# A change to a kernel

A Trainium2 kernel in raw Bass. Each change is traced through the code before it is run; then its result is given, and at the end why.

## The inputs

From the reference program:

~~~python
kernel_name = 'mk_recurrent_d1_jaxref_r4_b70172'
_drawn_inputs = setup_inputs
def setup_inputs(seed: int=0):
    np.random.seed(seed)
    _w = jnp.asarray
    def _L0_attn_setup():
        import jax, jax.numpy as jnp
        import numpy as np
        NUM_HEADS = 16
        key = jax.random.key(seed)
        ks = jax.random.split(key, 11)
        B, S, D = (4, 256, 256)
        M = 128
        hd = D // NUM_HEADS
        s = 0.02
        return {'x': jax.random.normal(ks[0], (B, S, D), jnp.float32), 'Wq': jax.random.normal(ks[1], (D, D), jnp.float32) * s, 'bq': jax.random.normal(ks[2], (D,), jnp.float32) * s, 'Wk': jax.random.normal(ks[3], (D, D), jnp.float32) * s, 'bk': jax.random.normal(ks[4], (D,), jnp.float32) * s, 'Wv': jax.random.normal(ks[5], (D, D), jnp.float32) * s, 'bv': jax.random.normal(ks[6], (D,), jnp.float32) * s, 'Wo': jax.random.normal(ks[7], (D, D), jnp.float32) * s, 'bo': jax.random.normal(ks[8], (D,), jnp.float32) * s, 'rel_k': jax.random.normal(ks[9], (2 * M + 1, hd), jnp.float32), 'rel_v': jax.random.normal(ks[10], (2 * M + 1, hd), jnp.float32)}
    _L0_attn_in = _L0_attn_setup()
    def _L0_ffn_setup():
        import jax, jax.numpy as jnp
        import numpy as np
        D = 256
        H = 1024
        E = 8
        B, N = (2, 512)
        key = jax.random.key(seed)
        ks = jax.random.split(key, 5)
        x = jax.random.normal(ks[0], (B, N, D), dtype=jnp.float32)
        W1 = jax.random.normal(ks[1], (E, D, H), dtype=jnp.float32) / np.sqrt(D)
        W2 = jax.random.normal(ks[2], (E, H, D), dtype=jnp.float32) / np.sqrt(H)
        Wg = jax.random.normal(ks[3], (D, E), dtype=jnp.float32) / np.sqrt(D)
        bg = jax.random.normal(ks[4], (E,), dtype=jnp.float32) * 0.01
        return {'x': x, 'W1': W1, 'W2': W2, 'Wg': Wg, 'bg': bg}
    _L0_ffn_in = _L0_ffn_setup()
    _d = {'L0_attn_x': _L0_attn_in['x'], 'L0_attn_Wq': _L0_attn_in['Wq'], 'L0_attn_bq': _L0_attn_in['bq'], 'L0_attn_Wk': _L0_attn_in['Wk'], 'L0_attn_bk': _L0_attn_in['bk'], 'L0_attn_Wv': _L0_attn_in['Wv'], 'L0_attn_bv': _L0_attn_in['bv'], 'L0_attn_Wo': _L0_attn_in['Wo'], 'L0_attn_bo': _L0_attn_in['bo'], 'L0_attn_rel_k': _L0_attn_in['rel_k'], 'L0_attn_rel_v': _L0_attn_in['rel_v'], 'L0_ffn_W1': _L0_ffn_in['W1'], 'L0_ffn_W2': _L0_ffn_in['W2'], 'L0_ffn_Wg': _L0_ffn_in['Wg'], 'L0_ffn_bg': _L0_ffn_in['bg']}
    _x0 = _d['L0_attn_x']
    _d['L0_attn_x'] = jax.random.normal(jax.random.fold_in(jax.random.key(seed), 1), (2, 2048, 256), dtype=_x0.dtype)
    del _x0
    return _d
def setup_inputs(seed=0):
    import zlib
    import numpy as np
    out = dict(_drawn_inputs(seed))
    spreads = {}
    factors = {'L0_attn_Wq': 4.998,
     'L0_attn_bq': 8.0,
     'L0_attn_Wk': 8.0,
     'L0_attn_bk': 64.0,
     'L0_attn_Wv': 8.0,
     'L0_attn_bv': 25.07,
     'L0_attn_bo': 7.984,
     'L0_attn_rel_k': 4.4,
     'L0_ffn_bg': 7.518}
    for name, (base, spread) in spreads.items():
        noise = np.random.default_rng([zlib.crc32(name.encode()), seed]).standard_normal(out[name].shape)
        drawn = base * np.exp(spread * noise) if base else spread * noise
        out[name] = jnp.asarray(drawn.astype(out[name].dtype))
    for name, factor in factors.items():
        out[name] = (out[name] * factor).astype(out[name].dtype)
    return out
~~~

## The kernel

This version passes the check below. Parts that the changes do not touch are left out, as marked.

~~~python
from contextlib import ExitStack
import concourse.bass as bass
from concourse import mybir
F32 = mybir.dt.float32
BF16 = mybir.dt.bfloat16
I32 = mybir.dt.int32
ALU = mybir.AluOpType
ACT = mybir.ActivationFunctionType
AX_X = mybir.AxisListType.X
P = 128
B, S, D = 2, 2048, 256
HEADS, HD = 16, 16
NBH = HEADS * B
NB = S // P
TILES = B * S // P
DC = D // P
M = 128
NE, FF = 8, 1024
FC = FF // P
XT = TILES + NE - 1
RING = 3
OUT_ROWS = (TILES + RING) * P
# ... lines 23 to 28 stand in the diff
ROWS = sum(RUNS) * HD
SHIFTS = 6
ALLROWS = ROWS + SHIFTS
BAND = 3 * P
RELS = 2 * M + 1
WIN = 4 * P
NEARW = 2 * M
CH = 4
# ... lines 37 to 43 stand in the diff
    out = []
    for b in blocks:
        if out and out[-1][0] + out[-1][1] == b:
# ... lines 47 to 50 left out
def wait(eng, sem, value):
    if not (isinstance(value, int) and value <= 0):
        eng.wait_ge(sem, value)
def chain(eng, sem):
    count = [0]
    def link(ins):
        count[0] += 1
        ins.then_inc(sem, 1)
        eng.wait_ge(sem, count[0])
    return link
def project(nc, io, dram, con, lg_all, pos_i, expert_i):
# ... lines 62 to 65 left out
    CTOK = CT * P
    HALF = HEADS // DC
    FIRST, REST = slice(0, QT), slice(QT, TILES)
    STACK_COUNT = 16 * 2 * TERMS
    with ExitStack() as ctx:
        def sb(name, shape, dt):
            return ctx.enter_context(nc.sbuf_tensor(name, shape, dt))
        def sem(name):
            return ctx.enter_context(nc.semaphore(name))
# ... lines 75 to 93 left out
        tp = [ctx.enter_context(nc.psum_tensor(f"tp{i}", [P, 512], F32)) for i in range(2)]
        pq = [ctx.enter_context(nc.psum_tensor(f"pq{i}", [P, 512], F32)) for i in range(2)]
        pv = [ctx.enter_context(nc.psum_tensor(f"pv{i}", [P, 512], F32)) for i in range(2)]
# ... lines 97 to 100 left out
        before = sb("before", [P, P], BF16)
# ... lines 102 to 112 left out
        first = sb("first", [P, NE], F32)
# ... lines 114 to 130 left out
        ident_set = sem("ident_set")
# ... lines 132 to 150 left out
        def stacks_out(eng, of, c, half):
            tab, which = ((dram["q_terms"], (0, 1, 2)), (dram["k_terms"], (2, 1, 0)))[of]
            for u in (2 * of, 2 * of + 1):
                eng.wait_ge(split_done, c * 4 + u + 1)
                for slot in range(TERMS):
                    dst = tab[HALF * (u % 2):HALF * (u % 2 + 1), slot * HD:(slot + 1) * HD, bass.ds(c * CTOK, CTOK)]
                    eng.dma_start(dst, terms[half][u][:, which[slot], :]).then_inc(stacked[of][half], 16)
        with nc.Block() as block:
            @block.sync
            def _(sp):
# ... lines 161 to 180 left out
                with sp.Fori(1, PAIRS) as pair_i:
                    c0 = pair_i * 2
# ... lines 183 to 250 left out
                def normalise(c, half, out_count):
                    wait(dve, tr_mm, c * CT - CT)
                    wait(dve, xn_out[half], out_count)
                    for k in range(CT):
                        t = c * CT + k
                        v.tensor_scalar(xn[half][:, k, :], x_all[:, bass.ds(t, 1), :].rearrange("p t d -> p (t d)"), mean[:, bass.ds(t, 1)],
                                        rstd[:, bass.ds(t, 1)], ALU.subtract, ALU.mult).then_inc(xn_ready, 1)
# ... lines 258 to 342 left out
            def _(act):
# ... lines 344 to 346 left out
                def turn(c, half):
                    wait(act, vg_mm, c * CT - CT)
                    for k in range(CT):
                        act.wait_ge(tr_mm, c * CT + k + 1)
                        nc.scalar.activation(xT[half][:, :, k * P:(k + 1) * P], tp[k % 2][:, 0:D].rearrange("p (c m) -> p c m", c=DC),
                                             ACT.Copy).then_inc(xT_evac, 1)
                def bias(c, half, stack_count, follow=True):
                    for of in range(2):
                        wait(act, stacked[of][half], stack_count)
                    for u in range(4):
# ... lines 357 to 359 left out
                        nc.scalar.activation(terms[half][u][:, 0, :], pq[u % 2][:, :], ACT.Identity, bias=b).then_inc(qk_evac, 1)
                        if u > 0 and follow:
                            second(c, half, u - 1)
                def second(c, half, u):
                    act.wait_ge(rest_ready, c * 4 + u + 1)
                    nc.scalar.activation(terms[half][u][:, 1, :], qf[half][u][:, :], ACT.Copy).then_inc(second_ready, 1)
# ... lines 366 to 374 left out
                with act.Fori(1, PAIRS) as pair_i:
                    c0 = pair_i * 2
# ... lines 377 to 384 left out
            def _(pe):
                def turn(c, half):
                    for k in range(CT):
                        pe.wait_ge(xn_ready, c * CT + k + 1)
                        wait(pe, xT_evac, c * CT + k - 1)
                        for d in range(DC):
                            mm = nc.tensor.transpose(tp[k % 2][:, d * P:(d + 1) * P], xn[half][:, k, d * P:(d + 1) * P], con["ident"][:, :])
                        mm.then_inc(tr_mm, 1)
                def queries_keys(c, half):
                    pe.wait_ge(xT_evac, c * CT + CT)
                    for u in range(4):
                        w = wq if u < 2 else wk
                        wait(pe, qk_evac, c * 4 + u - 1)
                        for d in range(DC):
                            mm = nc.tensor.matmul(pq[u % 2][:, :], w[:, d, (u % 2) * P:(u % 2 + 1) * P], xT[half][:, d, :],
                                                  start=(d == 0), stop=(d == DC - 1))
                        mm.then_inc(qk_mm, 1)
                def values(c, half):
                    for k in range(CT):
                        wait(pe, vg_evac, c * CT + k - 1)
                        for d in range(DC):
                            mm = nc.tensor.matmul(pv[k % 2][:, 0:D + NE], xT[half][:, d, k * P:(k + 1) * P], wvg[:, d, :],
                                                  start=(d == 0), stop=(d == DC - 1))
                        mm.then_inc(vg_mm, 1)
# ... lines 409 to 414 left out
                with pe.Fori(1, PAIRS) as pair_i:
                    c0 = pair_i * 2
# ... lines 417 to 429 left out
def attend(nc, io, dram, con, pos_i, slots, attn):
    with ExitStack() as ctx:
        def sb(name, shape, dt):
            return ctx.enter_context(nc.sbuf_tensor(name, shape, dt))
        def sem(name):
            return ctx.enter_context(nc.semaphore(name))
        def two(name, shape, dt):
            return [sb(f"{name}{i}", shape, dt) for i in range(2)]
        q_front = two("q_front", [ROWS, S], BF16)
        k_front = two("k_front", [ROWS, S], BF16)
        q_back = two("q_back", [ALLROWS, S], BF16)
        k_left = two("k_left", [ALLROWS, S], BF16)
        k_right = two("k_right", [ALLROWS, S], BF16)
        rel = two("rel", [P, CH, WIN], F32)
        band = two("band", [P, NB, BAND], F32)
        pwin = two("pwin", [P, CH, NEARW], F32)
        pwin_T = sb("pwin_T", [P, 2, S], F32)
        left_T = sb("left_T", [P, NB, P], F32)
        left_mask = sb("left_mask", [P, P], BF16)
        probs_T = two("probs_T", [P, S], F32)
        v_far = [two(f"v_far{k}", [P, NB, 32], F32) for k in range(2)]
        rv_ends = sb("rv_ends", [P, 2, HD], F32)
        rv_win = sb("rv_win", [P, 2, 32], F32)
        rv_left = sb("rv_left", [P, 32], F32)
# ... lines 454 to 461 stand in the diff
        shT = sb("shT", [P, CH, 32], BF16)
        rden = sb("rden", [P, NB], F32)
        zero = sb("zero", [P, CH, 2], F32)
        empty = sb("empty", [P, XT, 2], I32)
# ... lines 466 to 478 stand in the diff
        qf_in = [sem(f"qf_in{i}") for i in range(2)]
        kf_in = [sem(f"kf_in{i}") for i in range(2)]
        back_in = [sem(f"back_in{i}") for i in range(2)]
        v_in = sem("v_in")
        v_built = sem("v_built")
        s1_mm = sem("s1_mm")
        s1_used = sem("s1_used")
        r_mm = sem("r_mm")
        r_evac = sem("r_evac")
        ends_done = sem("ends_done")
        sides_done = sem("sides_done")
        rel_out = [sem(f"rel_out{r}") for r in range(4)]
# ... lines 491 to 497 stand in the diff
        rows_link = sem("rows_link")
        rows_copied = sem("rows_copied")
        band_ready = sem("band_ready")
        prob_out = [sem(f"prob_out{r}") for r in range(4)]
        win_in = [sem(f"win_in{i}") for i in range(2)]
# ... lines 503 to 505 left out
        bandT_mm = sem("bandT_mm")
        bandT_evac = sem("bandT_evac")
        winT_mm = sem("winT_mm")
        winT_evac = sem("winT_evac")
        left_ready = sem("left_ready")
        near_pv = sem("near_pv")
        all_pv = sem("all_pv")
# ... lines 513 to 519 stand in the diff
        x_copied = sem("x_copied")
        slots_in = sem("slots_in")
        class Step:
            def __init__(self, hb, off):
                self.dn, self.s = divmod(off, NB)
                self.hb = hb
                self.par = self.dn % 2
                self.head = hb + self.dn // 2
                self.n = hb * 2 + self.dn
                self.r, self.g = divmod(self.s, CH)
                self.valid = not isinstance(hb, int) or 0 <= self.n < NBH
            def count(self, per, more):
                return self.sum(2 * per, self.dn * per + more)
            def count2(self, per, more):
                return self.sum(per, self.dn // 2 * per + more)
            def sum(self, per, more):
                return self.hb * per + more if more else (self.hb - 1) * per + per
# ... lines 537 to 540 left out
        def loop(step):
            for hb in range(HEADS):
                for off in range(-NB if at_start(hb) else 0, 2 * NB + (LAG_O if at_end(hb) else 0)):
                    step(hb, off)
        def pieces(j, g, gap_right, gap_left):
            blocks = range(CH * g, CH * g + CH)
            sel = dict(right=[i for i in blocks if i <= j - gap_right], left=[i for i in blocks if i >= j + gap_left])
            return [(kind, (at[0] - CH * g) * P, (at[-1] + 1 - CH * g) * P) for kind, at in sel.items() if at]
        def far_pieces(j, g):
# ... lines 550 to 559 stand in the diff
                def step(hb, off):
                    if at_start(hb) and off == 1 - NB:
                        sp.dma_start(rv_ends[:, 0, :], io["rel_v"][0, :].partition_broadcast(P)).then_inc(const_in, 16)
                        sp.dma_start(rv_ends[:, 1, :], io["rel_v"][2 * M, :].partition_broadcast(P)).then_inc(const_in, 16)
                        sp.wait_ge(const_set, 1)
                        sp.dma_start(rv_win[:, 0, 0:HD], io["rel_v"][0:M, :]).then_inc(const_in, 16)
                        sp.dma_start(rv_win[:, 1, 0:HD], io["rel_v"][M:2 * M, :]).then_inc(const_in, 16)
                        sp.wait_ge(const_set, CONSTS + 3)
                    if off % NB == 0:
                        x = Step(hb, off + NB)
                        if x.valid:
                            wait(sp, s1_mm, x.count(64, -64))
                            load_stack(q_front[x.par], q_tab, 0, x, qf_in[x.par])
                            load_stack(k_front[x.par], k_tab, 1, x, kf_in[x.par])
                    if off % NB == 2:
# ... lines 575 to 580 left out
                    if off % NB == 4:
                        x = Step(hb, off)
                        if x.valid:
                            wait(sp, near_pv, x.count(2, -2))
                            wait(sp, v_built, x.count(1, 0))
# ... lines 586 to 594 left out
                    if y.valid:
                        sp.wait_ge(band_ready, y.count(16, 4 * y.r + 4))
                        wait(sp, win_in[y.r % 2], y.count(32, 16 * (y.r // 2 + 1) - 32))
                        sp.dma_start(dram["band_p"][y.par, 4 * y.r:4 * y.r + 4].rearrange("s p w -> p s w"),
                                     band[y.par][:, 4 * y.r:4 * y.r + 4, :]).then_inc(prob_out[y.r], 16)
                    x = Step(hb, off + LAG_R - 7)
                    r = x.r
                    if x.valid:
                        sp.wait_ge(rel_out[r], x.count(16, 16))
                        wait(sp, bandT_mm, x.count(16, min(4 * r + 5, NB) - 32))
                        wait(sp, prob_out[r], x.count(16, -16))
                        s0, s1 = 4 * r + (r == 0), 4 * r + 4 - (r == 3)
                        sp.dma_start(band[x.par][:, s0:s1, :], sheared(dram["rel"], x.par, s0, s1 - s0, WIN, WIN - 1, P, BAND)).then_inc(rel_in[x.par][r], 16)
                        if r == 0:
                            sp.dma_start(band[x.par][:, 0, P:BAND], sheared(dram["rel"], x.par, 0, 1, WIN, WIN - 1, 2 * P, BAND - P)[:, 0, :]).then_inc(rel_in[x.par][r], 16)
                        if r == 3:
                            sp.dma_start(band[x.par][:, NB - 1, 0:BAND - P], sheared(dram["rel"], x.par, NB - 1, 1, WIN, WIN - 1, P, BAND - P)[:, 0, :]).then_inc(rel_in[x.par][r], 16)
                    z = Step(hb, off - 13)
                    if z.valid:
                        sp.wait_ge(prob_out[z.r], z.count(16, 16))
                        wait(sp, winT_mm, z.count(16, 4 * z.r + 4 - 8))
                        sp.dma_start(pwin[z.r % 2][:, :, :], sheared(dram["band_p"], z.par, 4 * z.r, 4, BAND, BAND + 1, 0, NEARW)).then_inc(win_in[z.r % 2], 16)
                    x = Step(hb, off + LAG_R - 3)
                    r = x.r
                    if x.valid:
                        sp.wait_ge(sides_done, x.count(4, r + 1))
                        wait(sp, rel_in[x.par][r], x.count2(32 if r in (0, 3) else 16, 0))
                        sp.dma_start(dram["rel"][x.par, 4 * r:4 * r + 4].rearrange("s p w -> p s w"), rel[r % 2][:, :, :]).then_inc(rel_out[r], 16)
# ... lines 623 to 625 left out
                def load_stack(stack, t, of_keys, x, loaded):
                    row = 0
                    for n in RUNS:
                        first = (TERMS - n) * HD if of_keys else 0
                        sp.dma_start(stack[row:row + n * HD, :], t[x.head, first:first + n * HD, x.par * S:(x.par + 1) * S]).then_inc(loaded, 16)
                        row += n * HD
                def sheared(t, par, s, count, width, step_p, first, length):
                    return bass.AP(tensor=t.tensor, offset=t.offset + (par * NB + s) * P * width + first,
                                   ap=[[step_p, P], [P * width, count], [1, length]])
                loop(step)
# ... lines 636 to 638 left out
            def _(pool):
                pool.memset(rv_win[:, :, :], 0.0).then_inc(const_set, 1)
                pool.memset(zero[:, :, :], 0.0).then_inc(const_set, 1)
                pool.memset(part[:, :, :, :], LOWEST).then_inc(const_set, 1)
                for p in range(2):
# ... lines 644 to 657 stand in the diff
                pool.wait_ge(const_in, 16 * 4)
                nc.gpsimd.tensor_tensor(rv_left[:, 0:HD], rv_ends[:, 0, :], rv_ends[:, 1, :], ALU.subtract).then_inc(const_set, 1)
                nc.gpsimd.tensor_tensor(rv_win[:, :, 0:HD], rv_win[:, :, 0:HD], rv_ends[:, :, :], ALU.subtract).then_inc(const_set, 1)
                pool.wait_ge(const_set, CONSTS + 3)
                zero_sides = zero[:, :, :].unsqueeze(3).to_broadcast([P, CH, 2, M - 1])
                def copied(dst, src):
                    return nc.gpsimd.tensor_tensor(dst, src, zero[:, :, :], ALU.add)
                def step(hb, off):
                    q = Step(hb, off - 6)
                    if off % CH == 2 and q.valid:
                        pool.wait_ge(rows_tp, q.count(4, q.r + 1))
                        if q.r == 0:
                            wait(pool, st_mm, q.count(64, -64))
                        left = Step(hb, off - LAG_T - 2)
                        if left.valid:
# ... lines 673 to 678 stand in the diff
                            pool.wait_ge(slots_set, 16)
                        if hb in (1, 2):
                            pool.wait_ge(slots_filled, 16 * (TILES if hb == 2 else min(off, TILES)))
                        rows = q_back[q.par][ROWS:ALLROWS, q.r * CW:(q.r + 1) * CW].rearrange("p (g b c) -> p b g c", g=CH, b=P // 32)
                        for b in range(P // 32):
                            if b > 0:
                                pool.wait_ge(rows_link, q.count(12, 3 * q.r + b))
                            ins = nc.gpsimd.tensor_copy(rows[:, b], shT[32 * b:32 * b + SHIFTS, :, :])
                            ins.then_inc(rows_link if b < P // 32 - 1 else rows_copied, 1)
                        pool.wait_ge(rows_copied, q.count(4, q.r + 1))
                    w = Step(hb, off - LAG_T - 1)
                    if w.valid:
                        pool.wait_ge(bandT_evac, w.count(16, w.s + 1))
# ... lines 692 to 694 left out
                        nc.gpsimd.tensor_tensor(left_T[:, w.s, :], own, left_mask[:, :], ALU.mult).then_inc(left_ready, 1)
                    y = Step(hb, off - 4)
                    if off % CH == 0 and y.valid:
                        g = y.count(4, y.r)
                        k = y.count(20, 5 * y.r)
                        four = slice(4 * y.r, 4 * y.r + 4)
                        t = shb[y.r % 2][:, :, 0:SHIFTS].rearrange("p g (k t) -> p g k t", k=2)
                        pool.wait_ge(rmax_ready, g + 1)
                        wait(pool, rows_tp, y.count(4, y.r - 1))
                        nc.gpsimd.tensor_tensor(sh[:, :, :], rel_ends[y.par][:, four, 0:2],
                                                rmax[y.par][:, four].unsqueeze(2).to_broadcast([P, CH, 2]), ALU.subtract).then_inc(shift_link, 1)
# ... lines 706 to 708 left out
                        nc.gpsimd.tensor_tensor(sh[:, :, :], sh[:, :, :], t[:, :, :, 0], ALU.subtract).then_inc(shift_link, 1)
                        pool.wait_ge(shift_link, k + 3)
                        copied(t[:, :, :, 1], sh[:, :, :]).then_inc(shift_link, 1)
                        pool.wait_ge(shift_link, k + 4)
# ... lines 713 to 721 stand in the diff
                        ends = rel[x.r % 2][:, :, M:M + RELS:RELS - 1]
                        copied(rel_ends[x.par][:, 4 * x.r:4 * x.r + 4, 0:2], ends).then_inc(ends_done, 1)
                        sides = rel[x.r % 2][:, :, :].rearrange("p g (b w) -> p g b w", w=M)[:, :, 0:4:3, 1:M]
                        nc.gpsimd.tensor_tensor(sides, ends.unsqueeze(3).to_broadcast([P, CH, 2, M - 1]), zero_sides, ALU.add).then_inc(sides_done, 1)
                    z = Step(hb, off)
                    if off % NB == 9 and z.valid:
                        pool.wait_ge(v_in, z.count(16, 16))
                        wait(pool, all_pv, z.count(1, -1))
                        for k in range(2):
                            ins = nc.gpsimd.tensor_tensor(v_far[k][z.par][:, :, 0:HD], v_raw,
                                                          rv_ends[:, k, :].unsqueeze(1).to_broadcast([P, NB, HD]), ALU.add)
                        ins.then_inc(v_built, 1)
# ... lines 734 to 746 left out
                loop(step)
            @block.tensor
            def _(pe):
                def step(hb, off):
                    a = Step(hb, off)
                    t = Step(hb, off - LAG_T)
                    x = Step(hb, off + LAG_R)
                    w = Step(hb, off - LAG_T - 1)
# ... lines 755 to 765 stand in the diff
                    def left_values():
                        for g in range(CH):
                            mm = weighted(g, 0, CW, rv_left[:, :], left_T[:, CH * g:CH * g + CH, :].rearrange("p i c -> p (i c)"))
                        return mm
                    def near_values(b):
# ... lines 771 to 776 stand in the diff
                            wait(pe, out_evac, w.count(1, 0))
                        pe.wait_ge(exp_done, w.count(64, 4 * w.s + 4))
                        pe.wait_ge(bandT_evac, w.count(16, w.s + 1))
                        values = dict(right=v_far[1][w.par], left=v_far[0][w.par])
                        for nth in range(2):
                            for g in range(CH):
                                ps = all_pieces(w.s, g)
                                if nth < len(ps):
                                    kind, c0, c1 = ps[nth]
                                    mm = weighted(g, c0, c1, values[kind][:, w.s, :], probs_T[w.s % 2][:, g * CW + c0:g * CW + c1],
                                                  first=(w.s == 0 and nth == 0))
                        mm.then_inc(pv_done, 1)
                    if t.valid and t.s == 0:
                        if at_start(hb) and t.n == 0:
                            pe.wait_ge(shift_set, 8)
                            pe.wait_ge(const_set, CONSTS + 3)
                        pe.wait_ge(back_in[t.par], t.count2(144, 144))
                        pe.wait_ge(rows_copied, t.count(4, 3))
                    for u in range(CH):
                        if a.valid:
# ... lines 797 to 804 stand in the diff
                            if t.s == 0 and u == CH - 1:
                                pe.wait_ge(rows_copied, t.count(4, 4))
                            for kind, c0, c1 in far_pieces(t.s, u):
                                k = dict(right=k_right, left=k_left)[kind][t.par]
                                mm = nc.tensor.matmul(pst[u % 2][:, c0:c1], k[:, t.s * P:(t.s + 1) * P], q_back[t.par][:, u * CW + c0:u * CW + c1],
                                                      start=True, stop=True)
                            mm.then_inc(st_mm, 1)
                        if u == 0 and ended.s == NB - 1 and ended.valid:
                            pe.wait_ge(left_ready, ended.count(16, 16))
                            left_values().then_inc(all_pv, 1)
                        if u == 1 and x.valid:
# ... lines 816 to 845 stand in the diff
                for p in range(2):
                    nc.vector.memset(k_left[p][ROWS:ALLROWS, :], 0.0).then_inc(shift_set, 1)
# ... lines 848 to 851 left out
                    nc.vector.memset(k_right[p][ROWS:ROWS + 3, :], 0.0).then_inc(shift_set, 1)
                dve.wait_ge(const_set, CONSTS + 3)
# ... lines 854 to 866 stand in the diff
                        dve.wait_ge(ends_done, last.count(4, last.r + 1))
# ... lines 868 to 889 stand in the diff
                        if a.valid:
                            dve.wait_ge(s1_mm, a.count(64, 4 * a.s + u + 1))
                            blocks = range(CH * u, CH * u + CH)
# ... lines 893 to 899 stand in the diff
                                    dst = band[a.par][:, a.s, b * P:(b + len(sel)) * P]
                                    ins = nc.vector.tensor_tensor_reduce(dst, src, dst, 1.0, LOWEST, ALU.add, ALU.max, peak)
# ... lines 902 to 922 stand in the diff
                def step(hb, off):
                    ended = Step(hb, off - LAG_T - 2)
                    x = Step(hb, off + LAG_R)
                    t = Step(hb, off - LAG_T)
                    y = Step(hb, off - 5)
                    w = Step(hb, off - LAG_T - 1)
                    def finished():
# ... lines 930 to 939 stand in the diff
                            before = Step(hb, off + LAG_R - 8)
# ... lines 941 to 948 stand in the diff
                    for u in range(CH):
                        if t.valid:
                            act.wait_ge(st_mm, t.count(64, 4 * t.s + u + 1))
# ... lines 952 to 968 stand in the diff
    with ExitStack() as ctx:
        def sb(name, shape, dt):
            return ctx.enter_context(nc.sbuf_tensor(name, shape, dt))
        def sem(name):
            return ctx.enter_context(nc.semaphore(name))
        def two(name, shape, dt):
            return [sb(f"{name}{i}", shape, dt) for i in range(2)]
# ... lines 976 to 981 left out
        at = two("at", [P, D], F32)
        aT = two("aT", [P, DC, P], F32)
# ... lines 984 to 990 left out
        px = ctx.enter_context(nc.psum_tensor("px", [P, 512], F32))
        ph = [ctx.enter_context(nc.psum_tensor(f"ph{i}", [P, 512], F32)) for i in range(2)]
        pt = [ctx.enter_context(nc.psum_tensor(f"pt{i}", [P, 512], F32)) for i in range(2)]
        py = ctx.enter_context(nc.psum_tensor("py", [P, 512], F32))
# ... lines 995 to 1026 left out
        with nc.Block() as block:
# ... lines 1028 to 1069 left out
            def _(pe):
                def turn_attn(t, h):
                    pe.wait_ge(at_ready, t + 1)
                    wait(pe, a_evac, t - 1)
                    for d in range(DC):
                        mm = nc.tensor.transpose(pa[h][:, d * P:(d + 1) * P], at[h][:, d * P:(d + 1) * P], con["ident"][:, :])
                    mm.then_inc(a_tp, 1)
                def project_out(t, h):
                    pe.wait_ge(a_evac, t + 1)
                    wait(pe, s_ready, t - 1)
                    for d in range(DC):
                        mm = nc.tensor.matmul(po[h][:, 0:D], aT[h][:, d, :], wo[:, d, :], start=(d == 0), stop=(d == DC - 1))
                    mm.then_inc(o_mm, 1)
# ... lines 1083 to 1088 left out
                def turn_x(T):
                    pe.wait_ge(xs_in[T % RING], landed(T))
                    wait(pe, x_evac, T)
                    for d in range(DC):
                        mm = nc.tensor.transpose(px[:, d * P:(d + 1) * P], xs[T % RING][:, d * P:(d + 1) * P], con["ident"][:, :])
                    mm.then_inc(x_tp, 1)
                def hidden(T, e, half):
# ... lines 1096 to 1098 left out
                    for d in range(DC):
                        mm = nc.tensor.matmul(ph[half][:, :], xsT[T % 2][:, d, :], w1[:, e, d, half * 512:(half + 1) * 512],
                                              start=(d == 0), stop=(d == DC - 1))
                    mm.then_inc(h_mm, 1)
                def turn_hidden(T, half):
                    pe.wait_ge(gelu_done, T * 2 + (half + 1))
                    wait(pe, hT_evac, T * 2 + half - 1)
                    for k in range(4):
                        j = half * 4 + k
                        mm = nc.tensor.transpose(pt[half][:, k * P:(k + 1) * P], hid[T % 2][:, j * P:(j + 1) * P], con["ident"][:, :])
# ... lines 1109 to 1218 left out
        def sb(name, shape, dt):
            return ctx.enter_context(nc.sbuf_tensor(name, shape, dt))
        con = dict(ident=sb("ident", [P, P], F32), ident_bf=sb("ident_bf", [P, P], BF16), rel_k=sb("rel_k", [ROWS, RELS], BF16))
# ... lines 1222 to 1226 left out
        attn = sb("attn", [P, NBH, NB, HD], F32)
# ... lines 1228 to 1254 left out
~~~

## The check

Each version is built for the chip and then run in the instruction-level simulator with its race detector on. The run must end, and the outputs must be finite and agree with the reference within bounds. A version can fail by a data race, a semaphore race, a deadlock, NaN or inf, wrong values, a read of memory that it has not written, or a refusal by the build. The simulator fills memory that was never written with NaN and refuses most reads of bytes that still belong to an earlier tile.

## Change 1, to the kernel above

~~~diff
--- before.py
+++ after.py
@@ -23,6 +23,7 @@
 EPS = 1e-5
 SCALE = HD ** -0.5
 LOWEST = -3.0e38
+NO_KEY = -1.0e9
 TERMS = 3
 KTERM = (2, 1, 0, 1, 0, 0)
 RUNS = (3, 2, 1)
@@ -37,7 +38,7 @@
 CW = S // CH
 LAG_R = 14
 LAG_T = 18
-LAG_O = LAG_T + 5
+LAG_O = LAG_T + 6
 def band_blocks(i):
     return [j for j in (i - 1, i, i + 1) if 0 <= j < NB]
 def runs(blocks):
@@ -454,8 +455,6 @@
         part = sb("part", [P, NB, 3, CH], F32)
         lm = sb("lm", [P, CH, 3], F32)
         rmax = two("rmax", [P, NB], F32)
-        negm = two("negm", [P, NB], F32)
-        neg_scale = sb("neg_scale", [P, 1], F32)
         rel_ends = two("rel_ends", [P, NB, 3], F32)
         sh = sb("sh", [P, CH, 2], F32)
         shb = two("shb", [P, CH, 32], BF16)
@@ -466,13 +465,13 @@
         tok_i = sb("tok_i", [P, TILES, 2], I32)
         outT = pwin_T[:, 0, S - CW:S]
         v_raw = pwin_T[:, 1, S - CW:S - CW + NB * HD].rearrange("p (i d) -> p i d", d=HD)
-        ps1 = [ctx.enter_context(nc.psum_tensor(f"ps1_{i}", [P, 512], F32)) for i in range(2)]
+        ps1 = [ctx.enter_context(nc.psum_tensor(f"ps1_{i}", [P, 512], F32)) for i in range(3)]
         pst = [ctx.enter_context(nc.psum_tensor(f"pst{i}", [P, 512], F32)) for i in range(2)]
         pout = ctx.enter_context(nc.psum_tensor("pout", [P, 512], F32))
         prel = ctx.enter_context(nc.psum_tensor("prel", [P, 512], F32))
         pband = ctx.enter_context(nc.psum_tensor("pband", [P, 512], F32))
-        psmall = ctx.enter_context(nc.psum_tensor("psmall", [P, 512], F32))
-        pnear = psmall[:, 0:NEARW]
+        pnear = pband[:, 2 * P:4 * P]
+        pthird = prel[:, 3 * P:4 * P]
         const_in = sem("const_in")
         const_set = sem("const_set")
         shift_set = sem("shift_set")
@@ -491,7 +490,6 @@
         rel_in = [[sem(f"rel_in{p}{r}") for r in range(4)] for p in range(2)]
         max_link = sem("max_link")
         rmax_ready = sem("rmax_ready")
-        negm_ready = sem("negm_ready")
         shift_link = sem("shift_link")
         shift_ready = sem("shift_ready")
         rows_tp = sem("rows_tp")
@@ -513,7 +511,6 @@
         out_evac = sem("out_evac")
         back_mm = sem("back_mm")
         den_ready = sem("den_ready")
-        norm_done = sem("norm_done")
         tok_set = sem("tok_set")
         slots_set = sem("slots_set")
         slots_filled = sem("slots_filled")
@@ -550,10 +547,19 @@
             return pieces(j, g, 2, 2)
         def all_pieces(j, g):
             return pieces(j, g, 0, 1)
+        def turned_before(step, u):
+            first = LAG_O + NB - 1
+            return max(0, (step - first) // NB + (1 if (step - first) % NB or u > 2 else 0)) if step >= first else 0
+        def score_slot(hb, off, u):
+            step = hb * 2 * NB + off
+            return CH * step + u + turned_before(step, u)
+        def turned_slot(hb, off):
+            step = hb * 2 * NB + off
+            return min(CH * step + 3, CH * NB * NBH) + turned_before(step, 2)
         def near_columns(j):
             bl = band_blocks(j)
             return bl[0] * P, (bl[-1] + 1) * P
-        CONSTS = 20
+        CONSTS = 19
         with nc.Block() as block:
             @block.sync
             def _(sp):
@@ -644,14 +650,13 @@
                     pool.memset(rel_ends[p][:, :, :], 0.0).then_inc(const_set, 1)
                     pool.memset(shb[p][:, :, :], 0.0).then_inc(const_set, 1)
                     pool.memset(rel[p][:, :, 0:1], 0.0).then_inc(const_set, 1)
-                    pool.memset(band[p][:, 0, 0:P], 0.0).then_inc(const_set, 1)
-                    pool.memset(band[p][:, NB - 1, BAND - P:BAND], 0.0).then_inc(const_set, 1)
+                    pool.memset(band[p][:, 0, 0:P], NO_KEY).then_inc(const_set, 1)
+                    pool.memset(band[p][:, NB - 1, BAND - P:BAND], NO_KEY).then_inc(const_set, 1)
                     for v in (v_far[0][p], v_far[1][p]):
                         pool.memset(v[:, :, HD:HD + 1], 1.0)
                         pool.memset(v[:, :, HD + 1:32], 0.0).then_inc(const_set, 1)
                 pool.memset(left_mask[:, :], 1.0).then_inc(const_set, 1)
                 pool.memset(rv_left[:, :], 0.0).then_inc(const_set, 1)
-                pool.memset(neg_scale[:, :], -SCALE).then_inc(const_set, 1)
                 pool.wait_ge(const_set, CONSTS)
                 pool.affine_select(out=left_mask[:, :], in_=left_mask[:, :], compare_op=ALU.is_gt, fill=0.0, base=0,
                                    pattern=[[1, P]], channel_multiplier=-1).then_inc(const_set, 1)
@@ -673,6 +678,8 @@
                             pool.wait_ge(left_ready, left.count(16, left.s + 1))
                         sides = Step(hb, off + LAG_R - 4)
                         pool.wait_ge(sides_done, sides.count(4, sides.r + 1) if sides.valid else NBH * 4)
+                        lower = Step(hb, off - 5)
+                        pool.wait_ge(band_ready, lower.count(16, lower.s + 1) if lower.valid else NBH * 16)
                         if off % NB == 10:
                             pool.wait_ge(v_built, q.count(1, 1))
                         if hb == 0:
@@ -713,9 +720,12 @@
                         nc.gpsimd.tensor_tensor(sh[:, :, :], sh[:, :, :], t[:, :, :, 1], ALU.subtract).then_inc(shift_link, 1)
                         pool.wait_ge(shift_link, k + 5)
                         copied(t[:, :, :, 2], sh[:, :, :]).then_inc(shift_ready, 1)
-                        wait(pool, band_ready, y.count(16, 4 * y.r + 4 - 32))
-                        nc.gpsimd.tensor_tensor(negm[y.par][:, four], rmax[y.par][:, four], neg_scale[:, 0:1].to_broadcast([P, CH]),
-                                                ALU.mult).then_inc(negm_ready, 1)
+                    if y.valid:
+                        if y.g > 0:
+                            pool.wait_ge(rmax_ready, y.count(4, y.r + 1))
+                        bl = band_blocks(y.s)
+                        s = band[y.par][:, y.s, (bl[0] - y.s + 1) * P:(bl[-1] - y.s + 2) * P]
+                        nc.gpsimd.tensor_scalar(s, s, rmax[y.par][:, y.s:y.s + 1], None, ALU.subtract).then_inc(band_ready, 1)
                     x = Step(hb, off + LAG_R - 3)
                     if off % CH == 1 and x.valid:
                         pool.wait_ge(r_evac, x.count(16, 4 * x.r + 4))
@@ -755,11 +765,11 @@
                     o = Step(hb, off - LAG_O)
                     ended = Step(hb, off - LAG_T - 2)
                     def turn_back():
+                        bank = turned_slot(hb, off)
                         pe.wait_ge(out_evac, o.count(1, 1))
-                        wait(pe, norm_done, o.count(1, 0))
-                        wait(pe, r_evac, x.count(16, x.s + 1) if x.valid else NBH * 16)
+                        wait(pe, s1_used, bank - 2)
                         for r in range(CH):
-                            mm = nc.tensor.transpose(prel[:, r * P:(r + 1) * P], pwin_T[:, 0, S - CW + r * P:S - CW + (r + 1) * P], con["ident"][:, :])
+                            mm = nc.tensor.transpose(ps1[bank % 3][:, r * P:(r + 1) * P], pwin_T[:, 0, S - CW + r * P:S - CW + (r + 1) * P], con["ident"][:, :])
                         mm.then_inc(back_mm, 1)
                     def weighted(g, c0, c1, values, probs, first=False):
                         return nc.tensor.matmul(pout[32 * g:32 * g + 32, c0:c1], values, probs, start=first, stop=False, skip_group_check=True)
@@ -771,6 +781,22 @@
                         for g in range(CH):
                             mm = weighted(g, 0, CW, rv_win[:, b, :], pwin_T[:, b, g * CW:(g + 1) * CW])
                         return mm
+                    def turn_band_and_window():
+                        bl = band_blocks(t.s)
+                        pe.wait_ge(band_ready, t.count(16, bl[-1] + 1))
+                        wait(pe, bandT_evac, t.count(16, t.s))
+                        wait(pe, winT_evac, t.count(16, t.s))
+                        if bl[-1] > t.s:
+                            pe.wait_ge(r_evac, x.count(16, x.s + 1) if x.valid else NBH * 16)
+                        for i in bl:
+                            b = t.s - i + 1
+                            mm = nc.tensor.transpose(pthird if i > t.s else pband[:, (i - t.s + 1) * P:(i - t.s + 2) * P], band[t.par][:, i, b * P:(b + 1) * P], con["ident"][:, :])
+                        mm.then_inc(bandT_mm, 1)
+                        if t.g == 0:
+                            pe.wait_ge(win_in[t.r % 2], t.count(32, 16 * (t.r // 2 + 1)))
+                        for b in range(2):
+                            mm = nc.tensor.transpose(pnear[:, b * P:(b + 1) * P], pwin[t.r % 2][:, t.g, b * P:(b + 1) * P], con["ident"][:, :])
+                        mm.then_inc(winT_mm, 1)
                     def key_values():
                         if w.s == 0:
                             pe.wait_ge(v_built, w.count(1, 1))
@@ -797,8 +823,8 @@
                             if a.s == 0 and u == 0:
                                 pe.wait_ge(qf_in[a.par], a.count2(48, 48))
                                 pe.wait_ge(kf_in[a.par], a.count2(48, 48))
-                            wait(pe, s1_used, a.count(64, 4 * a.s + u - 1))
-                            nc.tensor.matmul(ps1[u % 2][:, :], q_front[a.par][:, a.s * P:(a.s + 1) * P], k_front[a.par][:, u * CW:(u + 1) * CW],
+                            wait(pe, s1_used, score_slot(hb, off, u) - 2)
+                            nc.tensor.matmul(ps1[score_slot(hb, off, u) % 3][:, :], q_front[a.par][:, a.s * P:(a.s + 1) * P], k_front[a.par][:, u * CW:(u + 1) * CW],
                                              start=True, stop=True).then_inc(s1_mm, 1)
                         if t.valid:
                             wait(pe, exp_done, t.count(64, 4 * t.s + u - 1))
@@ -816,30 +842,19 @@
                             if x.s == 0:
                                 pe.wait_ge(qf_in[x.par], x.count2(48, 48))
                             wait(pe, r_evac, x.count(16, x.s))
-                            if t.s == LAG_O - LAG_T:
-                                wait(pe, norm_done, t.count(1, 0))
+                            last = Step(hb, off - LAG_T - 1)
+                            if last.valid:
+                                pe.wait_ge(bandT_evac, last.count(16, last.s + 1))
                             nc.tensor.matmul(prel[:, 0:RELS], q_front[x.par][:, x.s * P:(x.s + 1) * P], con["rel_k"][:, :], start=True, stop=True).then_inc(r_mm, 1)
                         if u == (2 if w.s == 0 else 1) and w.valid:
                             key_values()
                         if u >= 2 and w.s == NB - 1 and w.valid:
                             pe.wait_ge(winT_evac, w.count(16, 16))
                             near_values(u - 2).then_inc(near_pv, 1)
+                        if u == 2 and t.valid:
+                            turn_band_and_window()
                         if u == 2 and o.s == NB - 1 and o.valid:
                             turn_back()
-                    if t.valid:
-                        bl = band_blocks(t.s)
-                        pe.wait_ge(band_ready, t.count(16, bl[-1] + 1))
-                        wait(pe, bandT_evac, t.count(16, t.s))
-                        for i in bl:
-                            b = t.s - i + 1
-                            mm = nc.tensor.transpose(pband[:, (i - t.s + 1) * P:(i - t.s + 2) * P], band[t.par][:, i, b * P:(b + 1) * P], con["ident"][:, :])
-                        mm.then_inc(bandT_mm, 1)
-                        if t.g == 0:
-                            pe.wait_ge(win_in[t.r % 2], t.count(32, 16 * (t.r // 2 + 1)))
-                        wait(pe, winT_evac, t.count(16, t.s))
-                        for b in range(2):
-                            mm = nc.tensor.transpose(pnear[:, b * P:(b + 1) * P], pwin[t.r % 2][:, t.g, b * P:(b + 1) * P], con["ident"][:, :])
-                        mm.then_inc(winT_mm, 1)
                 loop(step)
             @block.vector
             def _(dve):
@@ -854,13 +869,13 @@
                 def step(hb, off):
                     a = Step(hb, off)
                     i = a.s
-                    w = Step(hb, off - LAG_T - 1)
                     last = Step(hb, off - 1)
                     shifted = Step(hb, off - 5)
+                    o = Step(hb, off - LAG_O)
                     four = slice(4 * last.r, 4 * last.r + 4)
                     links = last.count(8, 2 * last.r)
                     def piece_maxima():
-                        dve.wait_ge(s1_used, last.count(64, 16 * last.r + 16))
+                        dve.wait_ge(s1_used, score_slot(hb, off - 1, CH - 1) + 1)
                         nc.vector.tensor_reduce(lm[:, :, :], part[:, four, :, :], AX_X, ALU.max).then_inc(max_link, 1)
                     def add_relative():
                         dve.wait_ge(max_link, links + 1)
@@ -868,22 +883,24 @@
                         nc.vector.tensor_tensor(lm[:, :, :], lm[:, :, :], rel_ends[last.par][:, four, :], ALU.add).then_inc(max_link, 1)
                     def row_maxima():
                         dve.wait_ge(max_link, links + 2)
-                        wait(dve, negm_ready, last.count(4, last.r + 1 - 8))
+                        wait(dve, shift_ready, last.count(4, last.r + 1 - 8))
+                        wait(dve, band_ready, last.count(16, 4 * last.r + 4 - 32))
                         nc.vector.tensor_reduce(rmax[last.par][:, four], lm[:, :, :], AX_X, ALU.max).then_inc(rmax_ready, 1)
                     maxima = (piece_maxima, add_relative, row_maxima)
                     def shift_rows():
                         dve.wait_ge(shift_ready, shifted.count(4, shifted.r + 1))
                         wait(dve, rows_copied, shifted.count(4, shifted.r))
                         nc.vector.transpose(shT[:, :, :].rearrange("p g k -> p (g k)"), shb[shifted.r % 2][:, :, :].rearrange("p g k -> p (g k)")).then_inc(rows_tp, 1)
-                    def window():
-                        dve.wait_ge(winT_mm, w.count(16, w.s + 1))
-                        if w.s == 0:
-                            wait(dve, near_pv, w.count(2, 0))
-                        if w.s == NB - CH:
-                            wait(dve, back_mm, w.count(1, 0))
-                            if Step(hb, off - LAG_T - 1 + NB).valid:
-                                dve.wait_ge(v_built, w.count(1, 2))
-                        nc.vector.tensor_copy(pwin_T[:, :, w.s * P:(w.s + 1) * P], pnear.rearrange("p (b c) -> p b c", b=2)).then_inc(winT_evac, 1)
+                    def normalise():
+                        back = ps1[turned_slot(hb, off) % 3][:, :].rearrange("p (r g d) -> p r g d", r=CH, g=CH)
+                        rv = rden[:, :].rearrange("p (r g) -> p r g", r=CH)
+                        dve.wait_ge(back_mm, o.count(1, 1))
+                        if o.n > 0:
+                            dve.wait_ge(s1_used, turned_slot(hb, off - NB) + 1)
+                        nc.vector.reciprocal(rv, back[:, :, :, HD]).then_inc(den_ready, 1)
+                        dve.wait_ge(den_ready, o.count(1, 1))
+                        dst = attn[:, o.n, :, :].rearrange("p (g r) d -> p r g d", g=CH)
+                        nc.vector.tensor_tensor(dst, back[:, :, :, 0:HD], rv.unsqueeze(3).to_broadcast([P, CH, CH, HD]), ALU.mult).then_inc(s1_used, 1)
                     for u in range(CH):
                         if a.valid and a.g == 0 and u == 0:
                             dve.wait_ge(rel_in[a.par][a.r], a.count2(32 if a.r in (0, 3) else 16, 32 if a.r in (0, 3) else 16))
@@ -893,7 +910,7 @@
                             parts = [(0, [j for j in blocks if j <= i - 2]), (1, [j for j in blocks if j >= i + 2]),
                                      (2, [j for j in blocks if abs(j - i) <= 1])]
                             for kind, sel in [(kind, sel) for kind, sel in parts if sel]:
-                                src = ps1[u % 2][:, (sel[0] - CH * u) * P:(sel[-1] + 1 - CH * u) * P]
+                                src = ps1[score_slot(hb, off, u) % 3][:, (sel[0] - CH * u) * P:(sel[-1] + 1 - CH * u) * P]
                                 peak = part[:, a.s, kind, u:u + 1]
                                 if kind == 2:
                                     b = sel[0] - i + 1
@@ -902,21 +919,12 @@
                                 else:
                                     ins = nc.vector.tensor_reduce(peak, src, AX_X, ALU.max)
                             ins.then_inc(s1_used, 1)
-                        if u == 0 and w.valid:
-                            window()
+                        if last.valid and last.g == CH - 1 and u < 3:
+                            maxima[u]()
                         if u == CH - 1 and off % CH == 1 and shifted.valid:
                             shift_rows()
-                        if last.valid and last.g == CH - 1 and u < 3:
-                            maxima[u]()
-                    o = Step(hb, off - LAG_O)
-                    if o.s == NB - 1 and o.valid:
-                        back = prel[:, :].rearrange("p (r g d) -> p r g d", r=CH, g=CH)
-                        rv = rden[:, :].rearrange("p (r g) -> p r g", r=CH)
-                        dve.wait_ge(back_mm, o.count(1, 1))
-                        nc.vector.reciprocal(rv, back[:, :, :, HD]).then_inc(den_ready, 1)
-                        dve.wait_ge(den_ready, o.count(1, 1))
-                        dst = attn[:, o.n, :, :].rearrange("p (g r) d -> p r g d", g=CH)
-                        nc.vector.tensor_tensor(dst, back[:, :, :, 0:HD], rv.unsqueeze(3).to_broadcast([P, CH, CH, HD]), ALU.mult).then_inc(norm_done, 1)
+                        if u == 2 and o.s == NB - 1 and o.valid:
+                            normalise()
                 loop(step)
             @block.scalar
             def _(act):
@@ -930,10 +938,24 @@
                         act.wait_ge(all_pv, ended.count(1, 1))
                         nc.scalar.activation(outT, pout[:, :], ACT.Copy).then_inc(out_evac, 1)
                     def near_keys():
-                        c0, c1 = near_columns(w.s)
-                        b0 = (w.s - 1) * P
-                        act.wait_ge(bandT_mm, w.count(16, w.s + 1))
-                        nc.scalar.activation(probs_T[w.s % 2][:, c0:c1], pband[:, c0 - b0:c1 - b0], ACT.Copy).then_inc(bandT_evac, 1)
+                        c0, c1 = near_columns(t.s)
+                        b0, mid = (t.s - 1) * P, (t.s + 1) * P
+                        act.wait_ge(bandT_mm, t.count(16, t.s + 1))
+                        act.wait_ge(winT_mm, t.count(16, t.s + 1))
+                        ins = nc.scalar.activation(probs_T[t.s % 2][:, c0:mid], pband[:, c0 - b0:mid - b0], ACT.Exp, scale=SCALE)
+                        if c1 > mid:
+                            ins = nc.scalar.activation(probs_T[t.s % 2][:, mid:c1], pthird, ACT.Exp, scale=SCALE)
+                        ins.then_inc(bandT_evac, 1)
+                    def window():
+                        act.wait_ge(winT_mm, w.count(16, w.s + 1))
+                        if w.s == 0:
+                            wait(act, near_pv, w.count(2, 0))
+                        if w.s == NB - CH:
+                            wait(act, back_mm, w.count(1, 0))
+                            if Step(hb, off - LAG_T - 1 + NB).valid:
+                                act.wait_ge(v_built, w.count(1, 2))
+                        nc.scalar.activation(pwin_T[:, :, w.s * P:(w.s + 1) * P], pnear.rearrange("p (b c) -> p b c", b=2),
+                                             ACT.Exp, scale=SCALE).then_inc(winT_evac, 1)
                     def relative():
                         act.wait_ge(r_mm, x.count(16, x.s + 1))
                         if x.g == 0:
@@ -941,8 +963,6 @@
                             wait(act, rel_out[before.r], before.count(16, 16) if before.valid else 0)
                             wait(act, ends_done, x.count(4, x.r - 1))
                         nc.scalar.activation(rel[x.r % 2][:, x.g, M:M + RELS], prel[:, 0:RELS], ACT.Copy).then_inc(r_evac, 1)
-                    if w.valid:
-                        near_keys()
                     if t.valid:
                         wait(act, pv_done, t.count(16, t.s - 1))
                         wait(act, left_ready, t.count(16, t.s - 1))
@@ -952,17 +972,14 @@
                             for _, c0, c1 in far_pieces(t.s, u):
                                 ins = nc.scalar.activation(probs_T[t.s % 2][:, u * CW + c0:u * CW + c1], pst[u % 2][:, c0:c1], ACT.Exp, scale=SCALE)
                             ins.then_inc(exp_done, 1)
+                        if u == 2 and t.valid:
+                            near_keys()
                         if u == 0 and ended.s == NB - 1 and ended.valid:
                             finished()
+                        if u == 0 and w.valid:
+                            window()
                         if u == 1 and x.valid:
                             relative()
-                    if y.valid:
-                        bl = band_blocks(y.s)
-                        c0, c1 = (bl[0] - y.s + 1) * P, (bl[-1] - y.s + 2) * P
-                        if y.g == 0:
-                            act.wait_ge(negm_ready, y.count(4, y.r + 1))
-                        nc.scalar.activation(band[y.par][:, y.s, c0:c1], band[y.par][:, y.s, c0:c1], ACT.Exp,
-                                             bias=negm[y.par][:, y.s:y.s + 1], scale=SCALE).then_inc(band_ready, 1)
                 loop(step)
 def experts(nc, io, dram, con, attn, expert_i, slots, out):
     SG = 4
~~~

### Trace

1. The hunks in the diff's order.
 - `NO_KEY` is added, and `LAG_O` goes from 23 to 24.
 - `negm` and `neg_scale` are removed.
 - PSUM: `ps1` has 3 banks and `psmall` is gone. `pnear` is `pband[:, 256:512]` and `pthird` is `prel[:, 384:512]`.
 - Semaphores `negm_ready` and `norm_done` are removed.
 - `turned_before`, `score_slot` and `turned_slot` are added, and `CONSTS` is 19.
 - Pool: edge memsets use `NO_KEY`, a `lower` wait is added, and an in-place subtract on `band` now raises `band_ready`.
 - PE: `turn_back` goes into `ps1`. `turn_band_and_window` runs at u==2. The relative matmul waits on `bandT_evac`.
 - DVE: waits count slots, `window` is gone, and `normalise` raises `s1_used`.
 - ACT: `near_keys` runs one step earlier with Exp, `window` with Exp is added, and the band Exp is removed.

2. PSUM space. 3 `ps1` + 2 `pst` + `pout` + `prel` + `pband` = 8 banks of 2 KiB, which is exactly the 8 per partition. SBUF use shrinks.

3. `CONSTS`. `rv_win`, `zero` and `part` give 3. Each p gives `rel_ends`, `shb`, `rel`, two `band` and two `v_far` increments, 7, so 14. `left_mask` and `rv_left` give 2. The total is 19. The affine select and the two subtracts make 22 = `CONSTS + 3`.

4. Slot numbering. Turns happen where `o.s == 15`, at global steps 39, 55, ..., 535.
 - Step 39: scores u=0..2 take 156, 157, 158. The turn takes min(159, 2048)+0 = 159. Score u=3 takes 4*39+3+1 = 160.
 - Step 40, u=0: 160+1 = 161. Step 55: u=2 gives 222+1 = 223, the turn gives 223+1 = 224, and u=3 gives 223+2 = 225.
 - End: step 511, u=3 gives 2047+30 = 2077. The turn at 519 gives 2048+30 = 2078, and the turn at 535 gives 2079.
 The numbering has no gap and no repeat. DVE raises `s1_used` in the same order: the score block for u=2 precedes `normalise()`, and u=3 comes after.

5. Bank reuse in `ps1`. Slot b uses bank b%3, last used by slot b-3, whose release makes `s1_used` b-2. Both `score_slot(...) - 2` and `bank - 2` are that value. `piece_maxima` waits for the previous step's u=3 slot plus 1, which includes any turn there. `s1_mm` still counts scores alone, and `turn_back` raises `back_mm`, so DVE's `a.count(64, ...)` holds.

6. Can `turn_back` and `normalise` block each other? At step 39 PE waits `s1_used` >= 157, which is DVE's u=0 of that step. DVE reaches `normalise` after u=2 and waits for `back_mm`. PE's score u=2 precedes the turn. `out_evac` came from `finished` at step 35. No cycle appears. `rden` is rewritten after `turned_slot(hb, off - NB) + 1`: at step 55 that is 160, raised by the first normalisation. The reciprocal's result is read after `den_ready`. The final range ends at off 55 of the last hb, where o has offset 31 and s=15, so the last head is turned.

7. `pband` sharing. In step t PE waits `bandT_evac` and `winT_evac` for all earlier steps, then writes blocks at 0:256 and the windows at 256:512. Would ACT read the bank during the window transposes? `near_keys` waits both `bandT_mm` and `winT_mm` at t.s+1. `window` reads `pnear` one step later, and the next PE writes wait for its `winT_evac`. No overlap remains, which matters because the Trainium skill (PSUM page) says that two engines in one bank and quadrant collide even at different columns.

8. `prel` sharing. The relative matmul writes 0:257 and `pthird` holds 384:512. At u=1 the matmul waits `last.count(16, last.s + 1)` on `bandT_evac`, so ACT's read of `pthird` from the previous step is over. At u=2 PE waits `r_evac` at x.s+1 before the third block, or 512 once x is past the last head. For t.s=15 no third block is written, so the skipped wait leaves no access to guard. DVE no longer touches this bank. The start flag on the matmul clears bits only, and neither user accumulates.

9. Column check. t.s=0: blocks 0 and 1; block 0 goes to `pband[:, 128:256]`, and `near_keys` reads from c0-b0 = 128 to mid-b0 = 256. Block 1 goes to `pthird` and lands in columns 128:256 of `probs_T`. t.s=7: blocks 6 and 7 fill 0:256, block 8 the third. t.s=15: mid=2048=c1, so only `pband` is read. In the two-instruction case the increment sits on the last ACT instruction, and the PSUM page gives ScalarE a strict FIFO queue, as the exact per-slot counts need.

10. Band values. DVE writes raw scores plus relative terms. DVE's `piece_maxima` waits on `s1_used` for the whole group, and the chain ends in `rmax_ready`. For y.g=0 pool already waited `g + 1`; for y.g>0 it waits `y.r + 1`. Group r gets its maxima at off=4r+4, exactly when y reaches 4r. So the subtract reads finished band and `rmax`. `rmax` is overwritten two heads later after `shift_ready` r+1-8 and `band_ready` 4r+4-32, which cover both pool readers. The pool operands are all SBUF, with a [P,1] scalar. The DRAM write and the PE transposes both wait on `band_ready`, whose only producer is now pool.

11. `lower` wait. It asks for the subtract made by pool in the preceding step (y then equals off-5), or 512 when that step lies past the end. Both are raised earlier in pool order, so there is no hang.

12. Values. Now exp(SCALE*(band - rmax)) is taken after the transpose, equal to the old exp(SCALE*band - SCALE*rmax). The edges that were 0 as probabilities must still give 0: `NO_KEY` is never touched by the subtract, whose range comes from `band_blocks`, nor by `rel_in`, which skips those columns. It reaches `band_p` through the full-width DMA, comes back in `pwin`, and Exp of -2.5e8 is 0. The window shear reads p+w <= 127+255 = 382 < 384, inside one row. In a transpose, a finite -1e9 does no harm. Exponents for real keys are bounded by the unchanged row maxima.

13. `probs_T` earlier write. `near_keys` for t follows ACT's waits on `pv_done` and `left_ready` at t.s-1, so the readers of t-2 in the same buffer are finished. Near and far columns are disjoint (gap 2). `key_values` waits `exp_done` and `bandT_evac` for w. The pool line forming `own` is left out. Its possible wait before overwriting `left_T` is not shown; in the old order w's transposes already preceded `left_values` on PE, so the old `bandT_evac` did not supply that ordering either.

14. `pwin_T` on ACT. `window` keeps the three waits: `near_pv` at w.s=0, `back_mm` and `v_built` at w.s=12. The turn of head n falls at w.s=4 of head n+1, ahead of 12. `finished` follows `all_pv`, after `near_values`, which waited `winT_evac` 16. `out_evac` then orders the turn's read.

15. Cycles between PE and ACT. PE u=1 needs ACT's `near_keys` of the preceding step. PE u=2 needs ACT's `window` (u=0) and `relative` (u=1). ACT's `near_keys` comes after its u=2 far Exp, whose `st_mm` PE raises before the turn. `finished` at u=0 needs PE's u=0 `left_values`, which needs pool's previous-step `left_ready`. Each dependency points backwards.

16. Weighing. The riskiest new access is the third block in `prel`, shared with the relative matmul. It closes with `pe.wait_ge(bandT_evac, last.count(16, last.s + 1))` on one side and the `r_evac` wait on the other. The slot count over three `ps1` banks closes by hand at the first turn, a later one and the tail. No fault was found; the residual doubt lies in the omitted pool lines around `left_T` and the builder's view of the gpsimd `tensor_scalar`. The forecast is a pass.

Verdict before the run: it passes the check (chance of passing: 87 in 100).

### Result

The version passed the check. It also gave the right result on a Trainium2 chip.

## Why change 1 passed

A near version failed with a data race:

~~~text
PsumBankConflict: PSUM bank conflict (core 0): Activation READ(pband) and the earlier PE WRITE(pband) both use PSUM bank 7, partitions 0-31, and nothing orders them: the earlier instruction is PE instruction #309 and engine Activation is only synchronized with PE instructions through #307.
Prior Instruction I-10796 :  PE Matmult out=[dt.float32@pband_set+384:[[512, 128], [1, 128]]] in=[dt.float32@ident_set:[[128, 128], [1, 128]], dt.float32@pwin0_set+128:[[1024, 128], [1, 128]]] start_tensor_calc=True stop_tensor_calc=True is_transpose=True tile_size=(128, 128) tile_position=(0, 0)  update:S[winT_mm]++1
[cut]
~~~

From that version to this one:

~~~diff
--- before.py
+++ after.py
@@ -896,4 +896,6 @@
                         rv = rden[:, :].rearrange("p (r g) -> p r g", r=CH)
                         dve.wait_ge(back_mm, o.count(1, 1))
+                        if o.n > 0:
+                            dve.wait_ge(s1_used, turned_slot(hb, off - NB) + 1)
                         nc.vector.reciprocal(rv, back[:, :, :, HD]).then_inc(den_ready, 1)
                         dve.wait_ge(den_ready, o.count(1, 1))
@@ -940,4 +942,5 @@
                         b0, mid = (t.s - 1) * P, (t.s + 1) * P
                         act.wait_ge(bandT_mm, t.count(16, t.s + 1))
+                        act.wait_ge(winT_mm, t.count(16, t.s + 1))
                         ins = nc.scalar.activation(probs_T[t.s % 2][:, c0:mid], pband[:, c0 - b0:mid - b0], ACT.Exp, scale=SCALE)
                         if c1 > mid:
~~~

The change puts `pnear` into `pband[:, 2 * P:4 * P]`, so the window transposes and the band transposes fill one PSUM bank. PE issues them back to back in `turn_band_and_window`: the band blocks raise `bandT_mm`, then the window blocks raise `winT_mm`. ACT reads the lower half in `near_keys`. With `bandT_mm` alone, that read can start while PE still writes columns 256 to 511.

The near version did that. The message names an Activation read of `pband` against PE #309, a write at `pband_set+384` from `pwin0_set+128` that updates `winT_mm`, with Activation synchronized only through #307. The columns are disjoint, but the rule works by bank and quadrant. Both the message and the Trainium skill (PSUM page) say so. The line `act.wait_ge(winT_mm, t.count(16, t.s + 1))` makes ACT wait for the step's last transpose. On the other side, PE's waits for `bandT_evac` and `winT_evac` hold back the next writes.

Before the change `pnear` lay in `psmall`, a separate bank, so a wait for `bandT_mm` was enough. The other shared bank, `prel` with `pthird`, is kept apart by PE's waits for `r_evac` and for `bandT_evac` at `last.s + 1`.

The trace in hindsight. The forecast was right. Step 7 decided it: it asked whether ACT reads the bank during the window transposes, closed that with the two waits in `near_keys`, and cited the bank and quadrant rule. Step 8 closed the `prel` pair. The slot numbers of step 4 recount correctly: 159, 160, 161, 224, 225, 2077, 2078 and 2079, as do the 19 and 22 of step 3. Step 9 rests the single increment after two ACT instructions on the strict FIFO queue. Step 13 left the wait before `left_T` is overwritten to omitted lines. The pass settles that doubt and the one about the Pool `tensor_scalar` for the check, and the separate chip run gave the right result.

To carry over. When a PSUM tensor is moved into a bank that another engine reads, and the two share a quadrant, make each reader wait for the last write to the whole bank, or the later write wait for the reader, even if the reader's own columns were finished earlier and the columns are disjoint.
